# A change to a kernel

A Trainium2 kernel in raw Bass. Each change is traced through the code before it is run; then its result is given, and at the end why.

## The inputs

From the reference program:

~~~python
kernel_name = 'mk_hybrid_d1_jaxref_r4_ea9ce1'
~~~

The reference program's inputs, by name, type and shape:

~~~text
L0_attn_a_x: float32 [4, 1024, 512]
L0_attn_a_in_proj_w: float32 [2192, 512]
L0_attn_a_conv_w: float32 [1152, 4]
L0_attn_a_conv_b: float32 [1152]
L0_attn_a_dt_bias: float32 [16]
L0_attn_a_A_log: float32 [16]
L0_attn_a_D: float32 [16]
L0_attn_a_norm_w: float32 [1024]
L0_attn_a_out_proj_w: float32 [512, 1024]
L0_attn_b_in_proj_w: float32 [512, 2368]
L0_attn_b_conv_w: float32 [1280, 4]
L0_attn_b_conv_b: float32 [1280]
L0_attn_b_A_log: float32 [64]
L0_attn_b_D: float32 [64]
L0_attn_b_dt_bias: float32 [64]
L0_attn_b_norm_w: float32 [1024]
L0_attn_b_out_proj_w: float32 [1024, 512]
L0_ffn_in_gamma: float32 [512]
L0_ffn_in_beta: float32 [512]
L0_ffn_agg_w: float32 [512, 512]
L0_ffn_agg_b: float32 [512]
L0_ffn_pn_gamma: float32 [512]
L0_ffn_pn_beta: float32 [512]
L0_ffn_d1_w: float32 [512, 2048]
L0_ffn_d1_b: float32 [2048]
L0_ffn_d2_w: float32 [2048, 512]
L0_ffn_d2_b: float32 [512]
L0_ffn_bc_w: float32 [512, 512]
L0_ffn_bc_b: float32 [512]
L0_ffn_gate_w: float32 [512, 512]
L0_ffn_gate_b: float32 [512]
L0_ffn_out_gamma: float32 [512]
L0_ffn_out_beta: float32 [512]
~~~

## The kernel

This version passes the check below. Parts that the changes do not touch are left out, as marked.

~~~python
from contextlib import ExitStack
import concourse.bass as bass
from concourse import mybir
F32 = mybir.dt.float32
F32R = mybir.dt.float32r
BF16 = mybir.dt.bfloat16
ALU = mybir.AluOpType
ACT = mybir.ActivationFunctionType
P = 128
DM = 512
KD = DM // P
E = 1024
KE = E // P
BATCH, SEQ = 4, 1024
TOK = BATCH * SEQ
# ... lines 16 to 26 left out
class Signals:
    def __init__(self, nc, program, tag):
        self.nc, self.program, self.tag, self.named = nc, program, tag, {}
    def __call__(self, name):
        if name not in self.named:
            self.named[name] = self.program.enter_context(self.nc.semaphore(f"{self.tag}_{name}"))
# ... lines 33 to 36 left out
class Steps:
# ... lines 38 to 42 left out
    def section(self, base):
        done = self.base + self.n
        self.base, self.n = base, 0
        return done
# ... lines 47 to 58 left out
def newton_rsqrt_column(nc, link, r, v, tmp):
    link(nc.vector.tensor_scalar(tmp, r, r, v, ALU.mult, ALU.mult))
    link(nc.vector.tensor_scalar(tmp, tmp, -0.5, 1.5, ALU.mult, ALU.add))
# ... lines 62 to 67 left out
def arenas(nc, ctx):
    words = {"w": KD * (2 * E + 2 * P + 64), "cv": 10 * SUP, "pre": 10 * (HALO + SUP), "z": KE * SUP, "x": 4 * DM}
    return {k: ctx.enter_context(nc.sbuf_tensor(f"shared_{k}", [P, n], F32)) for k, n in words.items()}
# ... lines 71 to 76 left out
def mixer_inputs(arena, cfg):
    return cut(arena["x"], 0, 2, DM), cut(arena["w"], 0, KD, cfg.proj)
def ffn_inputs(arena):
    return {"d1": cut(arena["w"], 0, KD, 2048), "agg": cut(arena["cv"], 0, KD, DM), "gate": cut(arena["pre"], 0, KD, DM),
            "x_in": [cut(arena["z"], 0, 4, DM), cut(arena["x"], 0, 4, DM)],
            "rows": [arena["w"][:, KD * 2048 + k * 512:KD * 2048 + (k + 1) * 512] for k in range(2)]}
def load_vectors(eng, dst, w, H, loaded):
    for name in ("dt_bias", "A_log", "D"):
        eng.dma_start(dst[name][:], w[name].rearrange("(a h) -> a h", a=1).to_broadcast([P, H])).then_inc(loaded, 16)
    eng.dma_start(dst["conv_w"][:], w["conv_w"].rearrange("(b p) t -> p b t", p=P)).then_inc(loaded, 16)
    eng.dma_start(dst["conv_b"][:], w["conv_b"].rearrange("(b p) -> p b", p=P)).then_inc(loaded, 16)
    eng.dma_start(dst["norm_w"][:], w["norm_w"].rearrange("(k p) -> p k", p=P)).then_inc(loaded, 16)
def load_ffn_vectors(eng, dst, w, loaded):
    for name, t in dst.items():
        if name != "d1_b":
            eng.dma_start(t[:], w[name].rearrange("(k p) -> p k", p=P)).then_inc(loaded, 16)
    for q in range(4):
        eng.dma_start(dst["d1_b"][:].rearrange("p (m q) -> p m q", q=4)[:, :, q],
                      w["d1_b"][q * 512:(q + 1) * 512].rearrange("(m p) -> p m", p=P)).then_inc(loaded, 16)
def load_in(sp, x_in, w_in, xs_src, w, x_loaded, xbc_loaded):
    sp.dma_start(x_in[:], xs_src[0]).then_inc(x_loaded, 16)
    sp.dma_start(w_in[:, :, E:], w["in_proj"].rearrange("(t p) n -> p t n", p=P)[:, :, E:]).then_inc(xbc_loaded, 16)
def load_z(sp, w_in, w, z_loaded):
    sp.dma_start(w_in[:, :, 0:E], w["in_proj"].rearrange("(t p) n -> p t n", p=P)[:, :, 0:E]).then_inc(z_loaded, 16)
def by_supertile(x):
    return x.rearrange("(s j p) d -> s p j d", p=P, j=2)
def by_group(x):
    return x.rearrange("(g t p) d -> g p t d", p=P, t=4)
def build_constants(nc, ctx, ffn_w, mixers, weights, arena, mixer_signals, x_src, first_mixer_buffers):
    def sb(name, shape, dt=F32):
        return ctx.enter_context(nc.sbuf_tensor(name, shape, dt))
    c = {}
    c["ident"] = sb("ident", [P, P])
    c["tri_le"] = sb("tri_le", [P, P])
    c["tri_gt"] = sb("tri_gt", [P, P])
    c["ones"] = sb("ones", [P, P])
    c["mean_w"] = sb("mean_w", [P, P])
    c["root"] = sb("root", [P, 2])
    c["ident_bf"] = sb("ident_bf", [P, P], BF16)
    c["masks"] = sb("masks", [P, 4, 4, P], BF16)
    c["masks_loaded"] = ctx.enter_context(nc.semaphore("masks_loaded"))
    c["of_head"] = sb("of_head", [P, 8])
    c["low_row"], c["sign_row"] = sb("low_row", [P, 1]), sb("sign_row", [P, 1])
    c["l_row"], c["s_row"] = sb("l_row", [P, 1]), sb("s_row", [P, 1])
    c["keep"] = sb("keep", [P, NSUP + 1])
    c["quad_row"] = sb("quad_row", [P, 1])
    hd = sb("hd", [P, 2, 4, 16])
    low = sb("low", [P, 8, 8])
    lrow = sb("lrow", [P, 16, 4])
    c["ffn"] = {k: sb(k, [P, KD]) for k in ("in_gamma", "in_beta", "agg_b", "pn_gamma", "pn_beta", "d2_b", "gate_b", "bc_b")}
    c["ffn"]["d1_b"] = sb("d1_b", [P, 16])
    c["ffn_loaded"], c["ffn_count"] = ctx.enter_context(nc.semaphore("ffn_loaded")), 16 * 12
    c["ffn_w"] = ffn_w
    c["weights"] = weights
    c["vectors"] = {m.tag: vectors(sb, m) for m in mixers}
    c["vectors_loaded"] = {m.tag: ctx.enter_context(nc.semaphore(f"vectors_loaded_{m.tag}")) for m in mixers}
    made, built = (ctx.enter_context(nc.semaphore(n)) for n in ("const_made", "const_built"))
    c["masked_bf"] = first_mixer_buffers()
    with nc.Block() as block:
        @block.sync
        def _(sp):
            w = weights[mixers[0].tag]
            x_in, w_in = mixer_inputs(arena, mixers[0])
            load_in(sp, x_in, w_in, by_supertile(x_src), w, mixer_signals("x_loaded"), mixer_signals("xbc_loaded"))
            load_z(sp, w_in, w, mixer_signals("z_loaded"))
        @block.scalar
        def _(act):
            with nc.allow_non_contiguous_dma(reason="small vectors"):
                m = mixers[0]
                load_vectors(act, c["vectors"][m.tag], weights[m.tag], m.H, c["vectors_loaded"][m.tag])
        @block.gpsimd
        def _(pool):
            k = [0]
            def step(ins):
                ins.then_inc(made, 1)
                k[0] += 1
                pool.wait_ge(made, k[0])
            for t, v in (("ident", 0.0), ("tri_le", 1.0), ("tri_gt", 1.0), ("ones", 1.0), ("mean_w", 1.0 / DM),
                         ("ident_bf", 0.0), ("masked_bf", 0.0), ("keep", 1.0)):
                step(nc.gpsimd.memset(c[t][:], v))
            step(nc.gpsimd.memset(c["root"][:], -0.5))
            for t in (hd, low, lrow):
                step(nc.gpsimd.memset(t[:], 0.0))
            step(nc.gpsimd.affine_select(out=c["ident"][:], in_=c["ident"][:], compare_op=ALU.not_equal, fill=1.0,
                                         base=0, pattern=[[-1, P]], channel_multiplier=1))
            step(nc.gpsimd.affine_select(out=c["ident_bf"][:], in_=c["ident_bf"][:], compare_op=ALU.not_equal,
                                         fill=1.0, base=0, pattern=[[-1, P]], channel_multiplier=1))
            step(nc.gpsimd.affine_select(out=c["masked_bf"][:], in_=c["masked_bf"][:], compare_op=ALU.is_ge,
                                         fill=MASKED, base=0, pattern=[[0, 4], [1, P]], channel_multiplier=-1))
            step(nc.gpsimd.affine_select(out=c["tri_le"][:], in_=c["tri_le"][:], compare_op=ALU.is_ge, fill=0.0,
                                         base=0, pattern=[[1, P]], channel_multiplier=-1))
            step(nc.gpsimd.affine_select(out=c["tri_gt"][:], in_=c["tri_gt"][:], compare_op=ALU.is_gt, fill=0.0,
                                         base=0, pattern=[[-1, P]], channel_multiplier=1))
            step(nc.gpsimd.affine_select(out=hd[:], in_=hd[:], compare_op=ALU.not_equal, fill=1.0,
                                         base=0, pattern=[[-1, 2], [-2, 4], [-8, 16]], channel_multiplier=1))
# ... lines 172 to 179 left out
        def _(dve):
            dve.wait_ge(made, c["steps"])
            nc.vector.tensor_reduce(c["of_head"][:], hd[:].rearrange("p o e c -> p (o e) c"), mybir.AxisListType.X, ALU.add).then_inc(built, 1)
            nc.vector.tensor_reduce(c["low_row"][:], low[:].rearrange("p a b -> p (a b)"), mybir.AxisListType.X, ALU.add
                                    ).then_inc(built, 1)
            nc.vector.tensor_reduce(c["l_row"][:], lrow[:].rearrange("p a b -> p (a b)"), mybir.AxisListType.X, ALU.add
                                    ).then_inc(built, 1)
            nc.vector.tensor_reduce(c["quad_row"][:], c["ident"][:].rearrange("p (q e) -> p e q", e=32)[:, 0:1, :],
                                    mybir.AxisListType.X, ALU.add).then_inc(built, 1)
            dve.wait_ge(built, 4)
            nc.vector.tensor_scalar(c["sign_row"][:], c["low_row"][:], -2.0, 1.0, ALU.mult, ALU.add).then_inc(built, 1)
            nc.vector.tensor_scalar(c["s_row"][:], c["l_row"][:], -1.0, 1.0, ALU.mult, ALU.add).then_inc(built, 1)
            dve.wait_ge(built, 6)
    return c
def mixer_phase(nc, sig, before, cfg, c, arena, later, psum, x_src, x_dst, w):
# ... lines 195 to 204 left out
    ctx = ExitStack()
    with ctx:
        def sb(name, shape, dt=F32):
            return ctx.enter_context(nc.sbuf_tensor(f"{cfg.tag}_{name}", shape, dt))
        x_in, w_in = mixer_inputs(arena, cfg)
        w_out = sb("w_out", [P, KE, DM])
# ... lines 211 to 215 left out
        x_res = sb("x_res", [P, 2, DM])
# ... lines 217 to 219 left out
        xn = cut(arena["x"], 2 * DM, 2, DM)
# ... lines 221 to 257 left out
        res_loaded = [sig("res_loaded0"), sig("res_loaded1")]
        stored = [sig("stored0"), sig("stored1")]
# ... lines 260 to 420 left out
        with nc.Block() as block:
            @block.sync
            def _(sp):
                for s in stored:
# ... lines 425 to 429 left out
                def load_res(i, j):
                    sp.wait_ge(stored[j], STORED + 16 * i)
                    sp.dma_start(x_res[:, j, :], tile_src[2 * i + j]).then_inc(res_loaded[j], 16)
                def store(i, j):
                    sp.wait_ge(out_done, FREE + 2 * i + j + 1)
                    sp.dma_start(tile_dst[2 * i + j], x_res[:, j, :]).then_inc(stored[j], 16)
                def step(i, m, prev, nxt):
# ... lines 437 to 440 left out
                    load_res(i, 1)
                    store(i, 0)
                    if nxt is not None:
                        load_res(nxt, 0)
                def load_next_phase():
# ... lines 446 to 453 left out
                    for t in stored:
# ... lines 455 to 457 left out
                load_res(0, 0)
# ... lines 459 to 475 left out
                for s in stored:
                    sp.wait_ge(s, STORED + 16 * NSUP)
            @block.tensor
            def _(pe):
                def project(dst, col, m):
                    for k in range(KD):
                        mm = nc.tensor.matmul(dst, w_in[:, k, col:col + m], xnT[:, k, :],
# ... lines 483 to 826 left out
            def _(dve):
# ... lines 828 to 831 left out
                def norm_stats(n):
# ... lines 833 to 838 left out
                    nc.vector.tensor_scalar(ln_v[:], mv[:, :, 1], LN_EPS, None, ALU.add).then_inc(var_ready, 1)
# ... lines 840 to 845 left out
                def dt_raw(sec):
                    dve.wait_ge(work_full, sec.full("dt"))
                    nc.vector.tensor_tensor(raw[:], sec.bank("dt")[:, 0:2 * H].rearrange("p (j h) -> p j h", j=2),
                                            dt_bias[:].unsqueeze(1).to_broadcast([P, 2, H]), ALU.add
# ... lines 850 to 853 left out
                def dt_finish(sec):
                    dve.wait_ge(sp_ready, sec.n + 1)
                    link(nc.vector.scalar_tensor_tensor(out=dt[:], in0=raw[:], scalar=0.0, in1=sp_e[:],
                                                        op0=ALU.max, op1=ALU.add))
                    link(nc.vector.tensor_tensor(a_step[:], dt[:], a_low[:].unsqueeze(1).to_broadcast([P, 2, H]),
                                                 ALU.mult))
                    link(nc.vector.tensor_scalar(a_step[:], a_step[:], -1.0, FLOOR, ALU.mult, ALU.max))
                    link(nc.vector.tensor_tensor(a_step[:], a_step[:], a_high[:].unsqueeze(1).to_broadcast([P, 2, H]),
                                                 ALU.mult))
                def conv_blocks(sec, group):
                    dve.wait_ge(tap_ready, FREE + sec.n * NB + group[-1] + 1)
                    for t in range(HALO):
                        for b in group:
                            m = cfg.blocks[b][1]
                            ins = nc.vector.scalar_tensor_tensor(
                                out=cv[0:m, b, :], in0=pre[0:m, b, t:t + SUP], scalar=conv_w[0:m, b, t:t + 1],
                                in1=cv[0:m, b, :], op0=ALU.mult, op1=ALU.add)
# ... lines 871 to 888 left out
                def next_decays(sec):
                    n = sec.n
                    dve.wait_ge(hilo_ready, FREE + 2 * n)
                    steps4 = a_step[:].rearrange("p j (g e) -> p (j g) e", e=8).unsqueeze(2).to_broadcast(
# ... lines 893 to 898 left out
                def make_xdt(sec, j):
# ... lines 900 to 904 left out
                    if PADDED:
                        xt4 = xt[:, j, :].rearrange("p (h o q) -> p h o q", o=2, q=HP)
                        dt4 = dt[:, j, :].rearrange("p (h o) -> p h o", o=2)
                        for odd in range(2):
                            ins = nc.vector.tensor_tensor(xdt[:, j, :, 32 * odd:32 * odd + HP], xt4[:, :, odd, :],
                                                          dt4[:, :, odd:odd + 1].to_broadcast([P, H // 2, HP]),
                                                          ALU.mult)
                        ins.then_inc(xdt_done, 1)
                    else:
                        nc.vector.tensor_tensor(xdt[:, j], xt[:, j, :].rearrange("p (h q) -> p h q", h=H),
                                                dt[:, j, :].unsqueeze(2).to_broadcast([P, H, HP]), ALU.mult
# ... lines 916 to 921 left out
                def masked_gt(sec):
# ... lines 923 to 926 left out
                    nc.vector.tensor_tensor(gt[:], sec.bank(b_and_g[-1])[:, GCOL:GCOL + 2 * P].rearrange("p (j l) -> p j l", j=2),
                                            tri_le[:].unsqueeze(1).to_broadcast([P, 2, P]), ALU.mult
                                            ).then_inc(gt_ready, 1)
                def small_sums(sec, j):
# ... lines 931 to 934 left out
                    nc.vector.scalar_tensor_tensor(out=flat[1], in0=sums_of, scalar=c["low_row"][0:R],
                                                   in1=flat[0].bitcast(F32), op0=ALU.mult, op1=ALU.add
                                                   ).then_inc(hilo_ready, 1)
                def exponent_sides(tile):
# ... lines 939 to 941 left out
                    nc.vector.tensor_scalar(flat[1], flat[0], c["l_row"][0:R], c["s_row"][0:R], ALU.mult, ALU.add
                                            ).then_inc(l_side_ready, 1)
                    nc.vector.tensor_scalar(lhs[0:R, 0:NSET, :].rearrange("p k l -> p (k l)"), flat[0],
                                            c["s_row"][0:R], c["l_row"][0:R], ALU.mult, ALU.add).then_inc(lhs_ready, 1)
                    dve.wait_ge(l_side_ready, tile + 1)
                    nc.vector.tensor_tensor(rhs[0][0:R], l_side[0:R, 0].unsqueeze(1).to_broadcast([R, 8, P]),
                                            c["of_head"][0:R].unsqueeze(2).to_broadcast([R, 8, P]), ALU.mult
                                            ).then_inc(rhs_ready[0], 1)
                def from_state(sec, j):
                    tile = 2 * sec.i + j
                    for q in range(2):
# ... lines 953 to 960 left out
                        nc.vector.tensor_tensor(y1[:, q * 512:(q + 1) * 512].rearrange("p (h q) -> p h q", h=hh),
                                                sec.bank(name)[:, :].rearrange("p (h q) -> p h q", h=hh),
                                                e3[:, 0, j, q * hh:(q + 1) * hh].unsqueeze(2).to_broadcast([P, hh, HP]),
                                                ALU.mult).then_inc(y1_ready, 1)
                def slot_mult(sec, j, s):
# ... lines 966 to 970 left out
                    nc.vector.tensor_tensor(d, d, gt[:, j].unsqueeze(1).to_broadcast([P, 8, P]), ALU.mult
                                            ).then_inc(m_ready, 1)
                def state_add(sec, j):
                    tile = 2 * sec.i + j
                    dve.wait_ge(dec_done, FREE + tile + 1)
                    if FOLD:
                        dve.wait_ge(work_full, sec.full(f"state{j}"))
                        nc.vector.tensor_tensor(state[:], state[:], sec.bank(f"state{j}")[:, :], ALU.add
                                                ).then_inc(state_ready, 2)
                        return
                    for q in range(2):
# ... lines 982 to 984 left out
                        nc.vector.tensor_tensor(half, half, sec.bank(name)[0:N, :], ALU.add
# ... lines 986 to 999 left out
                def rms_var(sec, name):
                    dve.wait_ge(work_full, sec.full(name))
                    nc.vector.tensor_scalar(rv[:], sec.bank(name)[:, 0:1], 1.0 / E, cfg.eps, ALU.mult, ALU.add
# ... lines 1003 to 1006 left out
                def out_add(sec, name, i, j):
                    dve.wait_ge(res_loaded[j], 16 * i + 16)
                    dve.wait_ge(work_full, sec.full(name))
                    nc.vector.scalar_tensor_tensor(out=x_res[:, j, :], in0=sec.bank(name)[:, :], scalar=rr[:],
                                                   in1=x_res[:, j, :], op0=ALU.mult, op1=ALU.add
# ... lines 1012 to 1130 left out
            def _(pool):
                def second_rhs(tile):
                    pool.wait_ge(l_side_ready, tile + 1)
                    nc.gpsimd.tensor_tensor(rhs[1][:], l_side[:, 1].unsqueeze(1).to_broadcast([P, 8, P]),
                                            c["of_head"][:].unsqueeze(2).to_broadcast([P, 8, P]), ALU.mult
# ... lines 1136 to 1139 left out
                def tile_steps(i, j, ln=None):
# ... lines 1141 to 1144 left out
                    if j == 0:
                        pool.wait_ge(kcol_ready, i + 1)
                        nc.gpsimd.tensor_tensor(e3[:, 0:3:2, 0, :], e3[:, 0:3:2, 0, :],
                                                kcol[:].unsqueeze(2).to_broadcast([P, 2, H]), ALU.mult
# ... lines 1149 to 1159 left out
                    nc.gpsimd.tensor_tensor(skip[:].rearrange("p (h q) -> p h q", h=H),
                                            xt[:, j, :].rearrange("p (h q) -> p h q", h=H),
                                            d_skip[:].unsqueeze(2).to_broadcast([P, H, HP]), ALU.mult
# ... lines 1163 to 1165 left out
                    nc.gpsimd.tensor_tensor(y1[:], y1[:], skip[:], ALU.add).then_inc(y1x_ready, 1)
                    pool.wait_ge(xdt_done, FREE + tile + 1)
                    pool.wait_ge(state_ready, FREE + 2 * tile)
                    if PADDED:
                        xw4 = xw[:].rearrange("p (h o q) -> p h o q", o=2, q=HP)
                        e4 = e3[:, 1, j, :].rearrange("p (h o) -> p h o", o=2)
                        for odd in range(2):
                            ins = nc.gpsimd.tensor_tensor(xw4[:, :, odd, :], xdt[:, j, :, 32 * odd:32 * odd + HP],
                                                          e4[:, :, odd:odd + 1].to_broadcast([P, H // 2, HP]), ALU.mult)
                        ins.then_inc(xw_ready, 1)
                    else:
                        nc.gpsimd.tensor_tensor(xw[:].rearrange("p (h q) -> p h q", h=H), xdt[:, j],
                                                e3[:, 1, j, :].unsqueeze(2).to_broadcast([P, H, HP]), ALU.mult
# ... lines 1179 to 1182 left out
                    nc.gpsimd.tensor_tensor(by_head, by_head,
                                            decays.unsqueeze(2).to_broadcast([P, H // 2 if FOLD else H, HP]), ALU.mult
# ... lines 1185 to 1187 left out
                for s in (skip_done, y1x_ready, dec_done, kept, xw_ready, folded):
                    pool.sem_inc(s, FREE)
                norm_rsqrt(0)
                norm_rsqrt(1)
                pool.wait_ge(small_loaded, 16 * 6)
                tile_steps(0, 0)
                tile_steps(0, 1, ln=2)
                with pool.Fori(0, NSUP - 3) as r:
                    tile_steps(r + 1, 0)
                    tile_steps(r + 1, 1, ln=r + 3)
                for i in (NSUP - 2, NSUP - 1):
                    tile_steps(i, 0)
                    tile_steps(i, 1)
def ffn_phase(nc, sig, before, tag, c, arena, following, psum, x_src, x_dst, w):
    K_STEPS, HID = 4, 2048
    KH = HID // P
    COLS = 32
    NQ = P // COLS
    MB = KH // NQ
    NT = 4
    GT = NT * P
    GROUPS = TOK // GT
    AHEAD = 3
    RAW = 2
    PLACES = ("mean", "var", "d1", "hid", "d2", "col")
    PRODUCTS = [(1, 3, 2, 1, 2, 1), (0, 1, 1, 1, 2, 1), (0, 1, 1, 1, 2, 1), (1, 3, 2, 1, 2, 1)]
    TILES = {"mean": (0,), "var": (1, 2), "d1": (3,)}
    assert GROUPS == 2 * BATCH and AHEAD < K_STEPS and sum(map(sum, PRODUCTS)) == RAW * KD * KD
    EPS = 1e-6
    ident = c["ident"]
    src_t = x_src.rearrange("(g t p) d -> g p t d", p=P, t=NT)
    dst_t = x_dst.rearrange("(g t p) d -> g p t d", p=P, t=NT)
    ctx = ExitStack()
    with ctx:
        def sb(name, shape, dt=F32):
            return ctx.enter_context(nc.sbuf_tensor(f"{tag}_{name}", shape, dt))
        loaded = ffn_inputs(arena)
        d1_w, agg_w, gate_w, x_in = loaded["d1"], loaded["agg"], loaded["gate"], loaded["x_in"]
# ... lines 1226 to 1232 stand in the diff
        tq = sb("tq", [P, NT, DM])
        stats, mv = sb("stats", [P, NT, 6]), sb("mv", [P, NT, 2])
        v_in, r_in, neg_mean, shift = (sb(k, [P, NT]) for k in ("v_in", "r_in", "neg_mean", "shift"))
        root = sb("root", [P, NT])
        stats2, mv2, r_out = sb("stats2", [P, NT, 6]), sb("mv2", [P, NT, 2]), sb("r_out", [P, NT])
        v_out = sb("v_out", [P, NT])
        carrier = sb("carrier", [P, 1])
        last = sb("last", [BATCH, DM])
        l_stats, l_mv, l_v, l_r = (sb(k, [BATCH, m]) for k, m in (("l_stats", 6), ("l_mv", 2), ("l_v", 1), ("l_r", 1)))
        th, cen, sq, msg = (sb(k, [P, KD, BATCH]) for k in ("th", "cen", "sq", "msg"))
        tt = sb("tt", [P, KD, COLS])
        m_v, m_r = sb("m_v", [P, BATCH]), sb("m_r", [P, BATCH])
        hid = sb("hid", [P, KH, COLS])
        hid_rows, delta_rows = loaded["rows"]
        batch_of = sb("batch_of", [P, BATCH])
        x_res = [x_res0, bc_w]
        inner = [d1_w[:, k, :].rearrange("p (k t) -> p k t", k=KD) for k in range(KD)] + \
            [d2_w[:, 4 * k:4 * k + 4, :] for k in range(KD)]
        x1T = [own[n][0][:] for n in range(AHEAD)] + [inner[2 * k] for k in range(4)] + [own[0][0][:]]
        gate = [own[n][1][:] for n in range(AHEAD)] + [inner[2 * k + 1] for k in range(4)] + [own[0][1][:]]
        seg, ybank, work = psum["seg"], psum["y"], psum["work"]
        col_ps = seg[0][:, 512:512 + KD * BATCH]
        hid_rows_ps = seg[0][:, 0:512]
        hid_ps = seg[1][:, 0:512]
        delta_ps = seg[0][:, 0:DM]
        mean_ps, var_ps = seg[1][:, 0:BATCH], seg[1][:, 512:512 + BATCH]
        o_ps = [seg[k // 2][:, (k % 2) * 512:(k % 2 + 1) * 512] for k in range(NT)]
        rows_loaded = sig("rows_loaded")
        w_agg, w_gate, w_d1, w_d2, w_bc = (sig(k) for k in ("w_agg", "w_gate", "w_d1", "w_d2", "w_bc"))
        last_loaded = sig("last_loaded")
        x_loaded = [sig("x_loaded0"), sig("x_loaded1")]
        res_loaded = [sig("res_loaded0"), sig("res_loaded1")]
        stored = [sig("stored0"), sig("stored1")]
        v_chain, p_chain = sig("v_chain"), sig("p_chain")
        rows_var, rows_r, rows_ready = sig("rows_var"), sig("rows_r"), sig("rows_ready")
        lastT_full, t_ready = sig("lastT_full"), sig("t_ready")
        col_full, th_ready = sig("col_full"), sig("th_ready")
        mean_full, sq_ready, var_full = sig("mean_full"), sig("sq_ready"), sig("var_full")
        mvar_ready, mr_ready = sig("mvar_ready"), sig("mr_ready")
        hid_full, pre_ready, hid_ready = sig("hid_full"), sig("pre_ready"), sig("hid_ready")
        hid_rows_full, hid_rows_ready = sig("hid_rows_full"), sig("hid_rows_ready")
        delta_full, delta_ready = sig("delta_full"), sig("delta_ready")
        msg_ready = sig("msg_ready")
        stats_ready, shift_ready = sig("stats_ready"), sig("shift_ready")
        x1_ready, x1T_full, x1T_ready = sig("x1_ready"), sig("x1T_full"), sig("x1T_ready")
# ... lines 1278 to 1308 stand in the diff
                    to_x, to_w = mixer_inputs(arena, cfg)
                    sp.wait_ge(x1_ready, NT * GROUPS)
                    sp.wait_ge(o_full, NT * 5)
                    sp.wait_ge(stored[0], 16)
                    load_in(sp, to_x, to_w, by_supertile(x_dst), mw, signals("x_loaded"), signals("xbc_loaded"))
                    load_z(sp, to_w, mw, signals("z_loaded"))
# ... lines 1315 to 1325 stand in the diff
                    pe.wait_ge(x1_ready, NT * n + t + 1)
                    if NT * n + t >= 2:
                        pe.wait_ge(x1T_ready, NT * n + t - 1)
                    for k in range(KD):
                        mm = nc.tensor.transpose(work[t % 2][:, k * P:(k + 1) * P], x1[:, t, k * P:(k + 1) * P],
                                                 ident[:])
                    mm.then_inc(x1T_full, 1)
                def logits(n, m, ks=range(KD)):
                    for k in ks:
                        if k == 0:
                            pe.wait_ge(x1T_ready, NT * n + NT)
                            if NT * n + m >= 2:
                                pe.wait_ge(gate_taken, NT * n + m - 1)
                        mm = nc.tensor.matmul(ybank[:, (m % 2) * 512:(m % 2 + 1) * 512], gate_w[:, k, m * P:(m + 1) * P],
                                              x1T[n][:, k, :], start=(k == 0), stop=(k == KD - 1))
                        if k == KD - 1:
                            mm.then_inc(gate_full, 1)
                made = [0]
                def beside(step, place):
                    if 1 <= step < AHEAD:
                        for t in TILES.get(place, ()):
                            prepare(step, t)
                    for _ in range(PRODUCTS[step][PLACES.index(place)]):
                        n, rest = divmod(made[0], KD * KD)
                        logits(n, rest // KD, (rest % KD,))
                        made[0] += 1
                def back(n, t):
                    pe.wait_ge(o_ready, KD * (n + 1))
                    if n >= 1:
                        pe.wait_ge(tq_ready, NT * (n - 1) + t + 1)
                    for m in range(KD):
                        mm = nc.tensor.transpose(o_ps[t][:, m * P:(m + 1) * P], gate[n][:, m, t * P:(t + 1) * P], ident[:])
                    mm.then_inc(o_full, 1)
                def row_product(w_sb):
                    for q in range(NQ):
                        mm = nc.tensor.matmul(delta_ps[q * COLS:(q + 1) * COLS, :], tt[:, q, :], w_sb[:, q, :],
                                              start=True, stop=True)
                    mm.then_inc(delta_full, 1)
                def to_columns(count):
# ... lines 1365 to 1423 left out
                for n in range(GROUPS):
                    nx, ah = n + RAW, n + AHEAD
                    if nx < GROUPS:
                        logits(nx, 0)
                        logits(nx, 1)
                    for t in range(NT):
                        back(n, t)
                        if ah < GROUPS:
                            prepare(ah, t)
                    if nx < GROUPS:
# ... lines 1434 to 1436 left out
            def _(act):
                def norm(n, t):
# ... lines 1439 to 1444 left out
                    if t == NT - 1 and n + 2 < GROUPS:
                        act.wait_ge(x1_ready, NT * (n + 1))
                        act.dma_start(x_in[n % 2][:], src_t[n + 2]).then_inc(x_loaded[n % 2], 16)
                def x1T_copy(n, t):
                    act.wait_ge(x1T_full, NT * n + t + 1)
                    if t == 0 and n == GROUPS - 1:
# ... lines 1451 to 1453 left out
                def sigmoid(n, m):
                    act.wait_ge(gate_full, KD * n + m + 1)
                    if m == 0 and n == GROUPS - 1:
# ... lines 1457 to 1490 left out
                for n in range(GROUPS):
                    nx, ah = n + RAW, n + AHEAD
                    if nx < GROUPS:
# ... lines 1494 to 1497 left out
                    if ah < GROUPS:
                        for t in range(NT):
                            x1T_copy(ah, t)
                    if nx < GROUPS:
                        sigmoid(nx, 2)
                        sigmoid(nx, 3)
                    if ah + 1 < GROUPS:
# ... lines 1505 to 1507 left out
            def _(dve):
# ... lines 1509 to 1513 left out
                def over_k(vec):
                    return vec[:].unsqueeze(1).to_broadcast([P, KD, BATCH])
                def over_b(vec, blocks=KD):
                    return vec[:].unsqueeze(2).to_broadcast([P, blocks, BATCH])
                def normalise_last(k, eps):
                    link(nc.vector.bn_stats(l_stats[:], last[:]))
                    link(nc.vector.bn_aggr(l_mv[:], l_stats[:]))
                    nc.vector.tensor_scalar(l_v[:], l_mv[:, 1:2], eps, None, ALU.add).then_inc(rows_var, 1)
                    dve.wait_ge(rows_r, k + 1)
                    ins = nc.vector.tensor_scalar(last[:], last[:], l_mv[:, 0:1], l_r[:], ALU.subtract, ALU.mult)
                    if k:
                        ins.then_inc(rows_ready, 1)
                    else:
                        link(ins)
                def statistics(n):
                    dve.wait_ge(x_loaded[n % 2], 16 * (n // 2 + 1))
                    for t in range(NT):
                        ins = nc.vector.bn_stats(stats[:, t, :], x_in[n % 2][:, t, :])
                    return ins
                def aggregate(n):
                    if n >= 1:
                        dve.wait_ge(shift_ready, n)
                    nc.vector.memset(carrier[:], 0.0)
                    for t in range(NT):
                        ins = nc.vector.bn_aggr(mv[:, t, :], stats[:, t, :])
                    ins.then_inc(stats_ready, 1)
                def gated(n, m):
                    if n < RAW:
                        dve.wait_ge(raw_ready, KD * n + m + 1)
                    else:
                        dve.wait_ge(gate_taken, KD * n + m + 1)
                    b = n // 2
                    nc.vector.scalar_tensor_tensor(out=gate[n][:, m, :], in0=gate[n][:, m, :], scalar=msg[:, m, b:b + 1],
                                                   in1=x1T[n][:, m, :], op0=ALU.mult, op1=ALU.add).then_inc(o_ready, 1)
                def back_statistics(n):
                    for t in range(NT):
                        dve.wait_ge(o_full, NT * n + t + 1)
                        ins = nc.vector.bn_stats(stats2[:, t, :], o_ps[t])
                    link(ins)
                    nc.vector.memset(carrier[:], 0.0)
                    for t in range(NT):
                        ins = nc.vector.bn_aggr(mv2[:, t, :], stats2[:, t, :])
                    ins.then_inc(stats2_ready, 1)
                def centre(n, t):
                    if t == 0:
                        dve.wait_ge(stats2_ready, n + 1)
                    nc.vector.scalar_tensor_tensor(out=tq[:, t, :], in0=o_ps[t], scalar=mv2[:, t, 0:1], in1=gamma_row[:],
                                                   op0=ALU.subtract, op1=ALU.mult).then_inc(tq_ready, 1)
# ... lines 1562 to 1568 stand in the diff
                                                   op0=ALU.mult, op1=ALU.add).then_inc(done, 1)
                t4 = tt[:, :, 0:BATCH]
                nc.vector.memset(tt[:], 0.0)
                nc.vector.memset(hid[:], 0.0)
                link(nc.vector.tensor_reduce(batch_of[:], ident[:].rearrange("p (q c) -> p c q", c=COLS)[:, 0:BATCH, :],
                                             mybir.AxisListType.X, ALU.add))
                dve.wait_ge(last_loaded, 16)
                normalise_last(0, LN_EPS)
                normalise_last(1, EPS)
                link(statistics(0))
                dve.wait_ge(lastT_full, 1)
                dve.wait_ge(c["ffn_loaded"], c["ffn_count"])
                col3 = col_ps.rearrange("p (k b) -> p k b", k=KD)
                link(nc.vector.tensor_tensor(t4, col3, over_b(in_gamma), ALU.mult))
                nc.vector.tensor_tensor(t4, t4, over_b(in_beta), ALU.add).then_inc(t_ready, 1)
                aggregate(0)
                dve.wait_ge(delta_full, 1)
                nc.vector.tensor_copy(delta_rows[:], delta_ps).then_inc(delta_ready, 1)
                dve.wait_ge(col_full, 1)
                nc.vector.tensor_tensor(th[:], col3, over_b(agg_b), ALU.add).then_inc(th_ready, 1)
                for step in range(K_STEPS):
                    ahead = step + 1
                    dve.wait_ge(mean_full, step + 1)
                    dve.wait_ge(th_ready, step + 1)
                    link(nc.vector.scalar_tensor_tensor(out=cen[:], in0=mean_ps.unsqueeze(1).to_broadcast(
                        [P, KD, BATCH]), scalar=-1.0, in1=th[:], op0=ALU.mult, op1=ALU.add))
                    nc.vector.tensor_tensor(sq[:], cen[:], cen[:], ALU.mult).then_inc(sq_ready, 1)
                    link(nc.vector.tensor_tensor(cen[:], cen[:], over_b(pn_gamma), ALU.mult))
                    dve.wait_ge(var_full, step + 1)
                    nc.vector.tensor_scalar(m_v[:], var_ps, EPS, None, ALU.add).then_inc(mvar_ready, 1)
                    dve.wait_ge(mr_ready, step + 1)
                    link(nc.vector.tensor_tensor(cen[:], cen[:], over_k(m_r), ALU.mult))
                    nc.vector.tensor_tensor(t4, cen[:], over_b(pn_beta), ALU.add).then_inc(t_ready, 1)
                    if ahead <= AHEAD:
                        counted = statistics(ahead)
                    dve.wait_ge(hid_rows_full, step + 1)
                    nc.vector.tensor_copy(hid_rows[:], hid_rows_ps).then_inc(hid_rows_ready, 1)
                    if ahead <= AHEAD:
                        link(counted)
                    dve.wait_ge(hid_full, step + 1)
                    nc.vector.tensor_tensor(hid[:, :, 0:BATCH],
                                            hid_ps.rearrange("p (k b) -> p k b", k=KH)[:, :, 0:BATCH],
                                            over_b(d1_b, KH), ALU.add).then_inc(pre_ready, 1)
                    if ahead <= AHEAD:
                        aggregate(ahead)
                    link(nc.vector.tensor_tensor(th[:], th[:], over_b(d2_b), ALU.add))
                    dve.wait_ge(delta_full, step + 2)
                    nc.vector.tensor_copy(delta_rows[:], delta_ps).then_inc(delta_ready, 1)
                    dve.wait_ge(col_full, step + 2)
                    nc.vector.tensor_tensor(th[:], th[:], col3, ALU.add).then_inc(th_ready, 1)
                dve.wait_ge(th_ready, K_STEPS + 1)
                nc.vector.tensor_copy(t4, th[:]).then_inc(t_ready, 1)
                dve.wait_ge(delta_full, K_STEPS + 2)
                nc.vector.tensor_copy(delta_rows[:], delta_ps).then_inc(delta_ready, 1)
# ... lines 1623 to 1629 stand in the diff
                        gated(n, m)
                    if n >= 1:
                        for t in range(NT):
                            centre(n - 1, t)
                        for t in range(NT):
                            finish(n - 1, t)
                    if ah < GROUPS:
                        link(statistics(ah))
                        aggregate(ah)
                    if n >= 1:
                        dve.wait_ge(r_out_ready, n)
                        dve.wait_ge(done, NT * n)
                    back_statistics(n)
                for t in range(NT):
                    centre(GROUPS - 1, t)
                for t in range(NT):
                    finish(GROUPS - 1, t)
            @block.gpsimd
            def _(pool):
                count = [0]
                def link(ins):
                    count[0] += 1
                    ins.then_inc(p_chain, 1)
                    pool.wait_ge(p_chain, count[0])
                def in_scale(n):
                    pool.wait_ge(stats_ready, n + 1)
                    if n >= 1:
                        pool.wait_ge(x1_ready, NT * n)
                    nc.gpsimd.tensor_scalar(neg_mean[:], mv[:, :, 0], -1.0, None, ALU.mult)
# ... lines 1659 to 1669 stand in the diff
                        pool.wait_ge(done, NT * n)
                    link(nc.gpsimd.tensor_scalar(v_out[:], mv2[:, :, 1], EPS, None, ALU.add))
                    nc.gpsimd.tensor_tensor(r_out[:], v_out[:], root[:], ALU.pow).then_inc(r_out_ready, 1)
                link(nc.gpsimd.memset(root[:], -0.5))
                for k in range(2):
                    pool.wait_ge(rows_var, k + 1)
                    nc.gpsimd.tensor_tensor(l_r[:], l_v[:], root[0:BATCH, 0:1], ALU.pow).then_inc(rows_r, 1)
                in_scale(0)
                for step in range(K_STEPS):
                    pool.wait_ge(mvar_ready, step + 1)
# ... lines 1680 to 1695 stand in the diff
    x0 = a["L0_attn_a_x"].rearrange("b s d -> (b s) d")
    y = out.rearrange("b s d -> (b s) d")
    mixer_a = Mixer("a", heads=16, head_dim=64, state=64, eps=1e-6, gate_scale=1.0, conv_scale=1.0, gate_first=True)
    mixer_b = Mixer("b", heads=64, head_dim=16, state=128, eps=1e-5, gate_scale=0.25, conv_scale=0.5,
                    gate_first=False)
    def part(prefix):
        return {k[len(prefix):].removesuffix("_w") if k.endswith("proj_w") else k[len(prefix):]: v
                for k, v in a.items() if k.startswith(prefix)}
    with ExitStack() as ctx:
        psum = {
            "work": [ctx.enter_context(nc.psum_tensor(f"work{k}", [P, 512], F32)) for k in range(2)],
            "seg": [ctx.enter_context(nc.psum_tensor(f"seg{k}", [P, 1024], F32)) for k in range(2)],
            "y": ctx.enter_context(nc.psum_tensor("y", [P, 1024], F32)),
        }
        mixer_signals, ffn_signals = Signals(nc, ctx, "m"), Signals(nc, ctx, "f")
        route = [x0] + x_mid[:len(STAGES) - 1] + [y]
        weights = {"a": part("L0_attn_a_"), "b": part("L0_attn_b_")}
        first = ExitStack()
        arena = arenas(nc, ctx)
        def first_mixer_buffers():
            return first.enter_context(nc.sbuf_tensor("masked_bf", [P, 4, P], BF16))
        c = build_constants(nc, ctx, part("L0_ffn_"), (mixer_a, mixer_b), weights, arena, mixer_signals, x0,
                            first_mixer_buffers)
        for k, stage in enumerate(STAGES):
            src, dst = route[k], route[k + 1]
            if stage == "A":
                with first:
                    mixer_phase(nc, mixer_signals, ffn_signals, mixer_a, c, arena, mixer_b, psum, src, dst, weights["a"])
            elif stage == "B":
                mixer_phase(nc, mixer_signals, ffn_signals, mixer_b, c, arena, None, psum, src, dst, weights["b"])
            else:
                following = (mixer_b, mixer_signals, weights["b"]) if k == 1 else None
                ffn_phase(nc, ffn_signals, mixer_signals, f"f{k}", c, arena, following, psum, src, dst, part("L0_ffn_"))
_OUTS = [((BATCH, SEQ, DM), "float32")]
def kernel(**inputs):
    import numpy as _np
    import concourse.bacc as _bacc
    from concourse import mybir as _mybir
# ... lines 1734 to 1748 left out
~~~

## The check

Each version is built for the chip and then run in the instruction-level simulator with its race detector on. The run must end, and the outputs must be finite and agree with the reference within bounds. A version can fail by a data race, a semaphore race, a deadlock, NaN or inf, wrong values, a read of memory that it has not written, or a refusal by the build. The simulator fills memory that was never written with NaN and refuses most reads of bytes that still belong to an earlier tile. The race detector takes semaphore waits and drains, with what follows from them, as order. Queue order serves between TensorE's matmuls and transposes, except in the row-tile case below; on another engine it does not order a compute instruction's write after an earlier compute instruction's read, whatever the distance. It also counts as data races, when nothing orders them, two engines on one PSUM bank and 32-partition quadrant, reads included; two matmuls from different row tiles of one tiling mode into one bank and quadrant; and two Pool instructions in which different Q7 cores both read or both write the same 16 partitions, the cores being counted from each operand's start partition. A wait on an engine's compute instruction covers its earlier compute instructions. Most reads of SBUF or PSUM bytes last written under another tensor's name are refused, padding included.

## Change 1, to the kernel above

~~~diff
--- before.py
+++ after.py
@@ -1226,7 +1226,7 @@
         d2_w, bc_w = sb("d2_w", [P, KH, DM]), sb("bc_w", [P, KD, DM])
         in_gamma, in_beta, pn_gamma, pn_beta = (c["ffn"][k] for k in ("in_gamma", "in_beta", "pn_gamma", "pn_beta"))
         agg_b, d2_b, d1_b, gate_b, bc_b = (c["ffn"][k] for k in ("agg_b", "d2_b", "d1_b", "gate_b", "bc_b"))
-        gamma_row, beta_row = sb("out_gamma_row", [P, DM]), sb("out_beta_row", [P, DM])
+        gamma_row = sb("out_gamma_row", [P, DM])
         x_res0 = sb("x_res", [P, NT, DM])
         x1 = sb("x1", [P, NT, DM])
         own = [(sb(f"x1T{k}", [P, KD, GT]), sb(f"gate{k}", [P, KD, GT])) for k in range(AHEAD)]
@@ -1278,31 +1278,37 @@
         gate_full, gate_taken, raw_ready = sig("gate_full"), sig("gate_taken"), sig("raw_ready")
         o_ready, o_full = sig("o_ready"), sig("o_full")
         stats2_ready, r_out_ready = sig("stats2_ready"), sig("r_out_ready")
-        res_beta, tq_ready, done = sig("res_beta"), sig("tq_ready"), sig("done")
+        beta_loaded = [sig("beta_loaded0"), sig("beta_loaded1")]
+        tq_ready, done = sig("tq_ready"), sig("done")
         with nc.Block() as block:
             @block.sync
             def _(sp):
                 def load_x(n):
                     sp.dma_start(x_in[n % 2][:], src_t[n]).then_inc(x_loaded[n % 2], 16)
-                def load_res(n):
+                def load_beta(n):
                     if n >= 2:
                         sp.wait_ge(stored[n % 2], 16 * (n // 2))
                     elif n == 1:
                         sp.wait_ge(delta_full, K_STEPS + 2)
-                    sp.dma_start(x_res[n % 2][:], src_t[n]).then_inc(res_loaded[n % 2], 16)
+                    sp.dma_start(x_res[n % 2][:], w["out_beta"].rearrange("(a t d) -> a t d", a=1, t=1).to_broadcast(
+                        [P, NT, DM])).then_inc(beta_loaded[n % 2], 16)
                 def store(n):
-                    sp.wait_ge(done, NT * (n + 1))
-                    sp.dma_start(dst_t[n], x_res[n % 2][:]).then_inc(stored[n % 2], 16)
+                    if n + 1 < GROUPS:
+                        sp.wait_ge(done, NT * (n + 1))
+                        sp.dma_start(dst_t[n], x_res[n % 2][:]).then_inc(stored[n % 2], 16)
+                    else:
+                        for t in range(NT):
+                            sp.wait_ge(done, NT * n + t + 1)
+                            sp.dma_start(dst_t[n][:, t], x_res[n % 2][:, t]).then_inc(stored[n % 2], 16)
                 sp.dma_start(last[:], x_src.rearrange("(b s) d -> b s d", b=BATCH)[:, SEQ - 1, :]
                              ).then_inc(last_loaded, 16)
                 sp.dma_start(d2_w[:], w["d2_w"].rearrange("(k p) n -> p k n", p=P)).then_inc(w_d2, 16)
                 load_x(1)
                 sp.dma_start(bc_w[:], w["bc_w"].rearrange("(k p) n -> p k n", p=P)).then_inc(w_bc, 16)
-                for dst, name in ((gamma_row, "out_gamma"), (beta_row, "out_beta")):
-                    sp.dma_start(dst[:], w[name].rearrange("(a d) -> a d", a=1).to_broadcast([P, DM])
-                                 ).then_inc(rows_loaded, 16)
-                load_res(0)
-                load_res(1)
+                sp.dma_start(gamma_row[:], w["out_gamma"].rearrange("(a d) -> a d", a=1).to_broadcast([P, DM])
+                             ).then_inc(rows_loaded, 16)
+                load_beta(0)
+                load_beta(1)
                 before.clear(sp)
                 def load_next_phase():
                     cfg, signals, mw = following
@@ -1315,11 +1321,11 @@
                 for n in range(GROUPS):
                     store(n)
                     if n + 2 < GROUPS:
-                        load_res(n + 2)
+                        load_beta(n + 2)
                     if n == 5 and following:
                         load_next_phase()
-                for s in stored:
-                    sp.wait_ge(s, 16 * (GROUPS // 2))
+                for k in range(2):
+                    sp.wait_ge(stored[k], 16 * (GROUPS // 2) + 16 * (NT - 1) * k)
             @block.tensor
             def _(pe):
                 def prepare(n, t):
@@ -1562,7 +1568,7 @@
                 def finish(n, t):
                     if t == 0:
                         dve.wait_ge(r_out_ready, n + 1)
-                    dve.wait_ge(res_beta, NT * n + t + 1)
+                    dve.wait_ge(res_loaded[n % 2], 16 * (n // 2 + 1))
                     dve.wait_ge(tq_ready, NT * n + t + 1)
                     xr = x_res[n % 2][:, t, :]
                     nc.vector.scalar_tensor_tensor(out=xr, in0=tq[:, t, :], scalar=r_out[:, t:t + 1], in1=xr,
@@ -1623,7 +1629,7 @@
                 dve.wait_ge(col_full, K_STEPS + 2)
                 nc.vector.tensor_tensor(msg[:], col3, over_b(bc_b), ALU.add).then_inc(msg_ready, 1)
                 dve.wait_ge(msg_ready, 1)
-                dve.wait_ge(rows_loaded, 32)
+                dve.wait_ge(rows_loaded, 16)
                 for n in range(GROUPS):
                     ah = n + AHEAD + 1
                     for m in range(KD):
@@ -1659,11 +1665,9 @@
                     link(nc.gpsimd.tensor_scalar(v_in[:], mv[:, :, 1], LN_EPS, None, ALU.add))
                     link(nc.gpsimd.tensor_tensor(r_in[:], v_in[:], root[:], ALU.pow))
                     nc.gpsimd.tensor_tensor(shift[:], neg_mean[:], r_in[:], ALU.mult).then_inc(shift_ready, 1)
-                def add_beta(n):
-                    pool.wait_ge(res_loaded[n % 2], 16 * (n // 2 + 1))
-                    for t in range(NT):
-                        nc.gpsimd.tensor_tensor(x_res[n % 2][:, t, :], x_res[n % 2][:, t, :], beta_row[:], ALU.add
-                                                ).then_inc(res_beta, 1)
+                def add_rows(n):
+                    pool.wait_ge(beta_loaded[n % 2], 16 * (n // 2 + 1))
+                    pool.dma_start(x_res[n % 2][:], src_t[n], accum_op=ALU.add).then_inc(res_loaded[n % 2], 16)
                 def out_scale(n):
                     pool.wait_ge(stats2_ready, n + 1)
                     if n >= 1:
@@ -1680,16 +1684,15 @@
                     nc.gpsimd.tensor_tensor(m_r[:], m_v[:], root[:], ALU.pow).then_inc(mr_ready, 1)
                     if step + 1 <= AHEAD:
                         in_scale(step + 1)
-                pool.wait_ge(rows_loaded, 32)
-                add_beta(0)
-                add_beta(1)
+                add_rows(0)
+                add_rows(1)
                 for n in range(GROUPS):
                     ah = n + AHEAD + 1
                     if ah < GROUPS:
                         in_scale(ah)
                     out_scale(n)
                     if n >= 1 and n + 1 < GROUPS:
-                        add_beta(n + 1)
+                        add_rows(n + 1)
 STAGES = "AFBF"
 def build(nc, out, **a):
     x_mid = [nc.dram_tensor(f"x_mid{k}", (TOK, DM), F32).ap() for k in range(3)]
~~~

### Trace

1. Hunks in order.
- Buffers: `beta_row` [P, 512] fp32 is dropped.
- Semaphores: `res_beta` goes, and `beta_loaded0`/`beta_loaded1` come.
- SP: `load_res` becomes `load_beta`, a broadcast of `out_beta` into `x_res[n % 2]`. The store of group 7 splits into four DMAs. Only gamma goes into `rows_loaded`.
- SP loop calls `load_beta(n + 2)`, and the final waits become 64 and 112.
- DVE `finish` waits on `res_loaded`. `rows_loaded` is waited for at 16.
- Pool: `add_beta` becomes `add_rows`, an accumulating DMA of `src_t[n]` into `x_res`. The Pool wait on `rows_loaded` is removed.

2. Space and semaphores. SBUF shrinks by 2 KiB per partition. Semaphores grow by one net in the "f" set. The total cannot be formed from the printed lines, but the growth is one. `sig` creates by name, so stages 1 and 3 share the new pair. The body of `clear` is left out. If it walks `named`, as the dictionary suggests, the new pair is covered.

3. Is the beta load legal? `w["out_beta"]` has 512 elements. `rearrange("(a t d) -> a t d", a=1, t=1)` gives [1, 1, 512], and `to_broadcast([P, NT, DM])` gives [128, 4, 512] with two zero steps. The destination `x_res0` is [128, 4, 512]. `bc_w` is [P, KD, DM], the same shape. Repeats stand only on the source, which the Trainium skill's DMA page allows; each destination element is named once. The outer dim of both sides is 128.

4. Is the accumulating DMA legal? `pool.dma_start(..., accum_op=ALU.add)` is issued from GpSimd. The Trainium skill's DMA page ties per-element accumulation to SWDGE, which is this queue. Source and destination are fp32, so there is no cast. `src_t[n]` is [p, t, d] with contiguous runs of 512 elements, below the 2048-element CCE maximum. The destination is SBUF, not PSUM. Roughly 512 runs per transfer, with SWDGE rather than a HWDGE queue, is a modest load.

5. Can the accumulate run before beta has landed? The same page warns that two DMAs are unordered even on one engine, and that an accumulate beside another access loses data.
- n=0: `load_beta(0)` brings `beta_loaded[0]` to 16, and Pool waits for 16.
- n=1: `beta_loaded[1]` reaches 16, wait 16.
- n=4: loads 0, 2 and 4 bring `beta_loaded[0]` to 48, wait 16*(2+1)=48.
- n=7: loads 1, 3, 5 and 7 give 64, wait 64.

Could two beta loads on one semaphore overlap and fill a count early? `load_beta(2)` is issued only after `stored[0]` reaches 16. That follows `done` 4, which follows DVE's wait on `res_loaded[0]` 16, which follows the accumulate of group 0, which follows `beta_loaded[0]` 16. So only one is in flight per semaphore, and the question closes there.

6. First writes. `x_res0` has no other writer before `load_beta(0)` in this phase. `bc_w` is loaded under `w_bc` and read by the row product; `load_beta(1)` waits for `delta_full` 6. DVE copies out counts 1, 2 to 5 and 6, so 6 is the last product, the one whose result goes with `bc_b` into `msg`. Its PE reads of `bc_w` are finished. The write over the `bc_w` load itself is ordered only if PE waited on `w_bc`; that line is left out, yet the old load sat behind the identical wait and this hunk leaves it alone.

7. `finish` against the accumulate. `dve.wait_ge(res_loaded[n % 2], 16 * (n // 2 + 1))`: for n=0 it is 16, n=3 is 32, n=7 is 64. Each comes from exactly one SWDGE DMA per group, whose full 16 means that all data landed. The next accumulate on that semaphore needs a beta load after the store of group n, so no mixed counts arise. Old `res_beta` was per tile; the new wait covers the whole group, which is stronger for t=0.

8. Value check. Before: x loaded, beta added. Now: beta loaded, x added. Both leave x + beta in fp32, and `finish` adds `tq * r_out`. Gamma alone is needed in `centre`; its single DMA gives 16, and DVE waits for 16. Does Pool still need `rows_loaded`? It no longer reads any row buffer, so the removed wait guarded only `beta_row`.

9. Does the wait chain cycle? Before the loop, Pool's `add_rows(1)` waits for beta 1, after `delta_full` 6. PE's sixth product needs `tt` from DVE after step 4, and DVE's needs of Pool there are `mr_ready` and `shift_ready`, all issued earlier in Pool order. DVE iteration 0: `aggregate(4)` needs `shift_ready` 4, given by `in_scale(3)` in step 2. Pool iteration 0: `in_scale(4)`, then `out_scale(0)` after `back_statistics(0)`; no add. Iteration 1: `out_scale(1)` needs `stats2_ready` 2; then `add_rows(2)` needs beta 2, `stored[0]` 16, `done` 4. DVE's `finish(0)` stands in iteration 1 before `back_statistics(1)`, so it is already through. Iteration 6: `add_rows(7)` needs `stored[1]` 48, from group 5, `done` 24, `finish(5)` in DVE iteration 6. That also precedes `back_statistics(6)`. Pool's last trip issues no add. Every wait points backwards.

10. SP order: `store(n)` waits `done` 4(n+1), then `load_beta(n + 2)` waits for `stored[n % 2]` 16*(n//2+1). For n=5: `done` 24, `stored[1]` 48. `load_next_phase` at n=5 waits `stored[0]` 16, which is group 0 covering rows 0 to 511, enough for the 256-row supertile. `before.clear(sp)` keeps its place.

11. Split store. n=7 waits `done` 29, 30, 31, 32, and stores `x_res[1][:, t]` each time. DVE increments `done` in order, and later `finish` calls write other t slices. Four DMAs share `stored[1]`, so an intermediate wait would be unsafe; the only later one is 16*4+16*3*1 = 112, and 3*16+4*16 = 112 exactly. `stored[0]` receives four stores, 64, wait 64. The `load_beta(7)` wait at 48 comes before any of these four.

12. DRAM side. Pool now reads `src_t[n]`, `x_src`, which the previous stage wrote and whose SP waited for its stores before its Block ended. Act already reads `src_t` in the same Block. `x_dst` is another tensor in `route`. All Pool accumulates are waited for by DVE before the Block ends, and beta loads by Pool, so the next phase's clear has no increment in flight.

13. Weighing. No fault was found. The riskiest access is the read-modify-write of `x_res` by the Pool DMA, closed by `pool.wait_ge(beta_loaded[n % 2], ...)` before it and `dve.wait_ge(res_loaded[n % 2], ...)` after it. What remains is the builder's acceptance of the two-dim broadcast and the omitted `clear`. The forecast is a pass.

Verdict before the run: it passes the check (chance of passing: 86 in 100).

### Result

The version failed with a semaphore race.

~~~text
SemaphoreRace: Pool (I-11747) drains, which waits for semaphore $175 f_res_loaded0 to reach 128, the software DGE's count for the DMAs it queued on it, but the semaphore is at 64 after being decremented or cleared without a dma_reset: on hardware Pool is still waiting (dma_reset the semaphore before clearing it).
~~~

## Trying a fix

The message sets Pool's software DGE count, 128, against the value 64 of `f_res_loaded0`. `STAGES = "AFBF"` runs `ffn_phase` twice, and `sig("res_loaded0")` returns one semaphore both times. Each phase queues groups 0, 2, 4 and 6 on it: 4 * 16 = 64, so 128 over both. The semaphore was cleared between them, likely by the mixer's left-out call of `clear`, while the DGE's count went on. Change 1 set this off with `pool.dma_start(..., accum_op=ALU.add).then_inc(res_loaded[n % 2], 16)`; the old loads came from SP. `res_loaded1` has the same slip with groups 1, 3, 5 and 7. A repair can reset the DGE count or never clear the pair. The form of a reset is not printed, so semaphores kept outside `Signals`, with counts running on, are the safer place.

~~~diff
--- before.py
+++ after.py
@@ -127,4 +127,6 @@
     c["ffn"]["d1_b"] = sb("d1_b", [P, 16])
     c["ffn_loaded"], c["ffn_count"] = ctx.enter_context(nc.semaphore("ffn_loaded")), 16 * 12
+    c["rows_added"] = [ctx.enter_context(nc.semaphore(f"rows_added{k}")) for k in range(2)]
+    c["rows_added_count"] = 0
     c["ffn_w"] = ffn_w
     c["weights"] = weights
@@ -1262,5 +1264,7 @@
         last_loaded = sig("last_loaded")
         x_loaded = [sig("x_loaded0"), sig("x_loaded1")]
-        res_loaded = [sig("res_loaded0"), sig("res_loaded1")]
+        res_loaded = c["rows_added"]
+        res_base = c["rows_added_count"]
+        c["rows_added_count"] += 16 * (GROUPS // 2)
         stored = [sig("stored0"), sig("stored1")]
         v_chain, p_chain = sig("v_chain"), sig("p_chain")
@@ -1569,5 +1573,5 @@
                     if t == 0:
                         dve.wait_ge(r_out_ready, n + 1)
-                    dve.wait_ge(res_loaded[n % 2], 16 * (n // 2 + 1))
+                    dve.wait_ge(res_loaded[n % 2], res_base + 16 * (n // 2 + 1))
                     dve.wait_ge(tq_ready, NT * n + t + 1)
                     xr = x_res[n % 2][:, t, :]
~~~

Both accumulate semaphores now stay out of `named` and run to 64 in stage 1 and 128 in stage 3, as the DGE counts them. DVE waits for 16 to 64, then 80 to 128. The pair replaces two others, so the semaphore total is unchanged. The failing drain stood at 64 of 64 for the second phase, so its accumulates had landed. Remaining risks are a left-out clear that reaches beyond `named`, and a hidden fault in the values. Chance of passing: 87 in 100.

The patched version passed the check.

The pass, not run on a chip, bears out that the uncleared pair with running counts cures the fault. It adds no wait and keeps the accumulate and the overlap, but ties each phase's DVE counts to the phases before it. That the mixer clears the set was a guess at left-out lines; the message shows only a clear or a decrement. No hunk was tested alone, and the printed lines show no other Pool DMA to mend.

## Why change 1 failed

The rule comes from the message: the software DGE keeps its own count of what was queued on a semaphore, and a clear without a `dma_reset` leaves that count standing, so Pool's drain waits for a value that the semaphore no longer reaches. The Trainium skill's DMA page asks for a dedicated semaphore that is 0 at first use. Before the change only SP DMAs incremented this pair. The chip's behaviour is not run.

The trace in hindsight. Step 2 noticed the decisive fact, "stages 1 and 3 share the new pair", then took clearing as the safe case: "the new pair is covered". It looked only at `beta_loaded`, which SP's queue increments, and not at `res_loaded`, whose increments had moved to Pool. Steps 5 and 7 counted within one phase, and their counts hold there. Step 12 closed with "no increment in flight", which assumes that a settled semaphore may be cleared whoever increments it, with no state kept by the software queue. Step 9 ended with "Every wait points backwards" but left out Pool's drain, which waits for the software DGE's count and not for a value written in the kernel.

The printed code showed most of the ingredients: the `pool.dma_start` in `add_rows`, `if name not in self.named`, two "F" stages, one `ffn_signals`, and `before.clear(sp)` in `ffn_phase`, which suggests a like clear of the ffn set in `mixer_phase`. The patched version carries the semaphore's value from one phase to the next, so the wait in `finish` needs a base, which a trace within one phase never asks for.

To carry over. When a change moves a DMA's increments to Pool's software queue, check whether that semaphore is cleared or decremented before a later drain of Pool, and compare the total over all phases with its value at the drain. A `dma_reset` before the clear serves, or a semaphore that is not cleared: one for each phase, or one whose waits count on from the earlier phases.
